# A change to a kernel

A Trainium2 kernel in raw Bass. Each change is traced through the code before it is run; then its result is given, and at the end why.

## The inputs

From the reference program:

~~~python
kernel_name = 'mk_xattn_ffn_d1_seqx_r8_d7d099'
_drawn_inputs = setup_inputs
def setup_inputs(seed: int=0):
    np.random.seed(seed)
    _w = jnp.asarray
    def _rec_inputs():
        import jax
        import jax.numpy as jnp
        _rk = jax.random.key(seed)
        x = 7.22e-05 + 1 * jax.random.normal(jax.random.fold_in(_rk, 1), (64, 64, 256), jnp.float32)
        _lenS = 64 - jax.random.randint(jax.random.fold_in(_rk, 7), (64,), 0, max(1, 64 // 4) + 1, jnp.int32)
        _lenS2 = 64 - jax.random.randint(jax.random.fold_in(_rk, 8), (64,), 0, max(1, 64 // 4) + 1, jnp.int32)
        _ctx_512P = jax.random.normal(jax.random.fold_in(_rk, 11), (64, 16, 64), jnp.float32)
        _ctx_512c = jax.random.dirichlet(jax.random.fold_in(_rk, 511), 0.3 * jnp.ones((16,), jnp.float32), (64, 64))
        _ctx_512t = jnp.einsum('bsk,bkd->bsd', _ctx_512c, _ctx_512P)
        _ctx_512t = _ctx_512t * jax.lax.rsqrt(jnp.mean(jnp.square(_ctx_512t)) + 1e-12) * 0.953939
        ctx_512 = -0.000514642 + 1.00011 * (_ctx_512t + 0.3 * jax.random.normal(jax.random.fold_in(_rk, 611), (64, 64, 64), jnp.float32))
        return (x, ctx_512)
    x, ctx_512 = _rec_inputs()
    def _L0_xattn_setup():
        import jax, jax.numpy as jnp
        import numpy as np
        B, S, E = (2, 256, 256)
        QH, KVH = (32, 8)
        D = E // QH
        G = QH // KVH
        DROPOUT = 1.0
        key = jax.random.key(seed)
        k1, k2, k3 = jax.random.split(key, 3)
        q = jax.random.normal(k1, (B, S, E), dtype=jnp.float32)
        k = jax.random.normal(k2, (B, S, E // G), dtype=jnp.float32)
        v = jax.random.normal(k3, (B, S, E // G), dtype=jnp.float32)
        return {'q': q, 'k': k, 'v': v}
    _L0_xattn_all = _L0_xattn_setup()
    _L0_xattn_in = {k: v for k, v in _L0_xattn_all.items() if k in ()}
    del _L0_xattn_all
    def _L0_ffn_setup():
        import jax, jax.numpy as jnp
        import numpy as np
        HIDDEN = 256
        INTER = 96
        N_EXPERTS = 32
        TOP_K = 8
        key = jax.random.key(seed)
        k = jax.random.split(key, 5)
        s = 1.0 / np.sqrt(HIDDEN)
        return {'hidden_states': jax.random.normal(k[0], (1, 128, HIDDEN), jnp.float32), 'gate_w': jax.random.normal(k[1], (HIDDEN, N_EXPERTS), jnp.float32) * s, 'w_gate': jax.random.normal(k[2], (N_EXPERTS, HIDDEN, INTER), jnp.float32) * s, 'w_up': jax.random.normal(k[3], (N_EXPERTS, HIDDEN, INTER), jnp.float32) * s, 'w_down': jax.random.normal(k[4], (N_EXPERTS, INTER, HIDDEN), jnp.float32) * (1.0 / np.sqrt(INTER))}
    _L0_ffn_all = _L0_ffn_setup()
    _L0_ffn_in = {k: v for k, v in _L0_ffn_all.items() if k in ('gate_w', 'w_gate', 'w_up', 'w_down')}
    del _L0_ffn_all
    return {'x': x, 'ctx_512': ctx_512, 'L0_ffn_gate_w': _L0_ffn_in['gate_w'], 'L0_ffn_w_gate': _L0_ffn_in['w_gate'], 'L0_ffn_w_up': _L0_ffn_in['w_up'], 'L0_ffn_w_down': _L0_ffn_in['w_down']}
def setup_inputs(seed=0):
    import zlib
    import numpy as np
    out = dict(_drawn_inputs(seed))
    spreads = {}
    factors = {}
    for name, (base, spread) in spreads.items():
        noise = np.random.default_rng([zlib.crc32(name.encode()), seed]).standard_normal(out[name].shape)
        drawn = base * np.exp(spread * noise) if base else spread * noise
        out[name] = jnp.asarray(drawn.astype(out[name].dtype))
    for name, factor in factors.items():
        out[name] = (out[name] * factor).astype(out[name].dtype)
    return out
~~~

## The kernel

This version passes the check below. Parts that the changes do not touch are left out, as marked.

~~~python
from contextlib import ExitStack
import numpy as np
import concourse.bass as bass
from concourse import mybir
F32 = mybir.dt.float32
F32R = mybir.dt.float32r
BF16 = mybir.dt.bfloat16
I32 = mybir.dt.int32
U32 = mybir.dt.uint32
ALU = mybir.AluOpType
ACT = mybir.ActivationFunctionType
AX = mybir.AxisListType
P = 128
B, S, E = 64, 64, 256
KV, G, D = 8, 4, 8
T = B * S
NT = T // P
NX, K, I = 32, 8, 96
CAP = 2 * (T * K // NX)
REGION = T + P
NULL = NX * REGION
ROW = E + NX + 1
NB = -(-(T * K // P + NX) // 8) * 8
NS = NB // 2
KEY0 = 1 << 18
EPS = 1e-5
SCALE = float(D) ** -0.5
NACC = 4
VC = D + 1
WG = 4
CONST_COLS = {}
_at = 0
for _name, _width in (("ident", P), ("tri", P), ("gmask", 2), ("ebase", NX), ("key0", NX), ("tok", 2), ("pad", 1),
                      ("tile", NB // P + 1), ("steps", CAP // P), ("ones", P)):
    CONST_COLS[_name] = slice(_at, _at + _width)
    _at += _width
NCONST = _at
NCH = NB // P + 1
def constants():
    c = np.zeros((P, NCONST), np.float32)
# ... lines 41 to 44 left out
    c[:, CONST_COLS["ebase"]] = np.arange(NX) * REGION
    c[:, CONST_COLS["key0"]] = KEY0 - np.arange(NX) * REGION
    c[:, CONST_COLS["tok"]] = p + P * np.arange(2) - 2 * P
    c[:, CONST_COLS["pad"]] = T + p
    c[:, CONST_COLS["tile"]] = p + P * np.arange(NCH)
    c[:, CONST_COLS["steps"]] = P * np.arange(CAP // P)
    c[:, CONST_COLS["ones"]] = 1.0
    return c
class Step:
    def __init__(self, q, r, ring):
        self.q, self.r, self.ring = q, r, ring
    def at(self, d):
        return Step(self.q + (self.r + d) // self.ring, (self.r + d) % self.ring, self.ring)
    @property
    def n(self):
        return self.q * self.ring + self.r
    def within(self, count):
        return not isinstance(self.q, int) or 0 <= self.n < count
def run_frames(eng, frame, ring, first, loop_from, loop_to, last):
    for n in range(first, loop_from):
        frame(Step(n // ring, n % ring, ring))
    with eng.Fori(loop_from // ring, loop_to // ring) as i:
        for k in range(ring):
            frame(Step(i, k, ring))
    for n in range(loop_to, last + 1):
        frame(Step(n // ring, n % ring, ring))
def due(value):
    return not isinstance(value, int) or value > 0
def at_most(value, most):
    return min(value, most) if isinstance(value, int) else value
def settle(eng, turns):
    eng.sem_inc(turns, 1)
def build(nc, x, ctx_in, gate_w, w_gate, w_up, w_down, const, out):
    xf = x.rearrange("b s e -> (b s) e")
    cf = ctx_in.rearrange("b s e -> (b s) e")
    outf = out.rearrange("b s e -> (b s) e")
    table = nc.dram_tensor("table", (NULL + P, ROW), F32, kind="Internal").ap()
    acc = [nc.dram_tensor(f"acc{i}", (T + P, E), F32, kind="Internal").ap() for i in range(NACC)]
    with ExitStack() as stack:
        def sem(name):
            return stack.enter_context(nc.semaphore(name))
        def sems(name, n):
            return [sem(f"{name}{i}") for i in range(n)]
        def allocate(where):
            def sb(name, shape, dt=F32):
                return where.enter_context(nc.sbuf_tensor(name, shape, dt))
            return sb
        sb = allocate(stack)
        con = sb("con", [P, NCONST])
        tri_b = sb("tri_b", [P, P], BF16)
        ones_b = sb("ones_b", [P, P], BF16)
        gw = sb("gw", [P, 2, NX])
        pad_row = sb("pad_row", [P, ROW])
        key_base = sb("key_base", [P, NX])
        w_gu = [sb(f"w_gu_{x}", [P, 2, NX * 2 * I], F32R) for x in ("hi", "lo")]
        stage = [sb(f"stage{i}", [P, 2, WG, 2 * I]) for i in range(2)]
        tile_rows = sb("tile_rows", [1, 2 * NCH * P], I32)
        pad_at = sb("pad_at", [1, NX], I32)
        def cc(name):
            return con[:, CONST_COLS[name]]
        ident = cc("ident")
        phase_a = ExitStack()
        sb = allocate(phase_a)
# ... lines 108 to 155 left out
        values = sb("values", [P, 2, NCH])
        pad_f = sb("pad_f", [P, NX])
        phase_a.close()
        phase_b = ExitStack()
        sb = allocate(phase_b)
        w_dn = [sb(f"w_dn_{x}", [I, NX * E], F32R) for x in ("hi", "lo")]
        rows = [sb(f"rows{i}", [P, 2, ROW]) for i in range(2)]
        x_t = [[sb(f"x_t_{x}{i}", [P, 2, 2, P], F32R) for i in range(2)] for x in ("hi", "lo")]
        gated = [sb(f"gated{i}", [P, 2, I]) for i in range(2)]
        inner = [sb(f"inner{i}", [P, 2, I]) for i in range(2)]
        h_t = [[sb(f"h_t_{x}{i}", [I, 2, P], F32R) for i in range(2)] for x in ("hi", "lo")]
        y = [sb(f"y{i}", [P, 2, E]) for i in range(4)]
        weight = [sb(f"weight{i}", [P, 2]) for i in range(2)]
        tokens = [sb(f"tokens{i}", [P, 2], U32) for i in range(4)]
        phase_b.close()
        phase_c = ExitStack()
        sb = allocate(phase_c)
        CR = 4
        part = [[sb(f"part{i}_{a}", [P, CR * E]) for a in range(NACC)] for i in range(2)]
        phase_c.close()
        psum = stack.enter_context(nc.psum_tensor("psum", [P, 8, 512], F32))
        def bank(n, k=1):
            return psum[:, n:n + k, :].rearrange("p k c -> p (k c)")
        scores_p = [bank(0, 2), bank(2, 2)]
        sub_t_p = bank(4, 2)
        turn_p = bank(6)
        out_p = bank(7)[:, 0:KV * G * VC].rearrange("p (h c) -> p h c", c=VC)
        logits_p = turn_p[:, 0:NX]
        before_p = turn_p[:, 0:NX]
        tile_p = turn_p[:, NX:2 * NX]
        x_t_p = [bank(0), bank(1)]
        gu_p = [bank(2), bank(3)]
        h_t_p = bank(4)
        y_p = [bank(5), bank(6)]
        def key_view(jj, low):
            return k_parts[:, :, jj, low, :].rearrange("t jp (x d) -> t jp x d", d=D)
        def key_source(k, jj):
            return (ctx_t[k][:, 32 * jj:32 * jj + 32].rearrange("t (jp d) -> t jp d", d=D).unsqueeze(2)
                    .broadcast_to([P, 4, 4, D]))
        def query_source(jj):
            return (q_n[:, P * jj:P * jj + P].rearrange("t (n f) -> t n f", f=16).unsqueeze(2)
                    .broadcast_to([P, 8, 2, 16]))
# ... lines 198 to 201 left out
        consts_made = sem("consts_made")
# ... lines 203 to 206 left out
        stage_lo = sem("stage_lo")
# ... lines 208 to 261 left out
        routed = sem("routed")
        table_step = sem("table_step")
        values_made = sem("values_made")
        values_turned = sem("values_turned")
        tiles_known = sem("tiles_known")
        pads_out = sem("pads_out")
        rows_in = sems("rows_in", 2)
        x_turned = sem("x_turned")
        x_hi = sem("x_hi")
        x_lo = sem("x_lo")
        weight_made = sem("weight_made")
        tokens_made = sem("tokens_made")
        gu_made = sem("gu_made")
        gated_made = sem("gated_made")
        inner_made = sem("inner_made")
        h_turned = sem("h_turned")
        h_hi = sem("h_hi")
        h_lo = sem("h_lo")
# ... lines 280 to 286 left out
        NGRP = NX // WG
        block = stack.enter_context(nc.Block())
        @block.sync
        def _(sp):
            sp.dma_start(con[:, :], const).then_inc(consts_in, 16)
            sp.dma_start(gw[:, :, :], gate_w.rearrange("(c p) e -> p c e", p=P)).then_inc(consts_in, 16)
            def load_gate_up(g):
                if due(g - 1):
                    sp.wait_ge(stage_lo, g - 1)
                for c in range(2):
                    for k, w in enumerate((w_gate, w_up)):
                        sp.dma_start(stage[g % 2][:, c, :, k * I:(k + 1) * I],
                                     w[WG * g:WG * g + WG, c * P:(c + 1) * P, :].rearrange("e p i -> p e i")
                                     ).then_inc(stage_in[g % 2], 16)
            def load_front(t):
                k = t.r
                if due(t.n - 1):
                    sp.wait_ge(q_normed, t.n - 1)
                sp.dma_start(x_q[k][:, :], xf[bass.ds(t.n * P, P), :]).then_inc(x_q_in[k], 16)
                if due(t.n - 1):
                    sp.wait_ge(k_lo, t.n - 1)
                sp.dma_start(ctx_t[k][:, :], cf[bass.ds(t.n * P, P), :]).then_inc(ctx_in_s[k], 16)
                if due(t.n - 1):
                    sp.wait_ge(v_copied, t.n - 1)
# ... lines 311 to 314 left out
            def frame(t):
                if t.at(2).within(NT):
                    load_front(t.at(2))
                if t.within(NT):
                    if due(t.n - 1):
                        sp.wait_ge(x1_made, t.n - 1)
                    sp.dma_start(x_r[t.r][:, :], xf[bass.ds(t.n * P, P), :]).then_inc(x_r_in[t.r], 16)
                if t.at(-1).within(NT):
                    u = t.at(-1)
                    sp.wait_ge(x1_made, u.n + 1)
                    sp.dma_start(acc[0][bass.ds(u.n * P, P), :], x1[u.r][:, :]).then_inc(x1_out[u.r], 16)
            frame(Step(-1, 0, 2))
            frame(Step(-1, 1, 2))
# ... lines 328 to 335 left out
            sp.dma_start(acc[0][T:T + P, :], zeros[:, 0:E]).then_inc(zero_out, 16)
            sp.dma_start(table[NULL:NULL + P, :], pad_row[:, :]).then_inc(null_out, 16)
            run_frames(sp, frame, 2, 0, 2, 28, NT)
            def load_down(g):
                if due(NGRP + g - 1):
                    sp.wait_ge(stage_lo, NGRP + g - 1)
                sp.dma_start(stage[g % 2][0:I, :, :, :].rearrange("i c e w -> i (c e w)")[:, 0:WG * E]
                             .rearrange("i (e h) -> i e h", h=E),
                             w_down[WG * g:WG * g + WG, :, :].rearrange("e i h -> i e h")
                             ).then_inc(stage_in[g % 2], 16)
            load_down(0)
            load_down(1)
            for k in range(2):
                sp.wait_ge(sent[k], 16 * K * (NT // 2))
                sp.wait_ge(x1_out[k], 16 * (NT // 2))
            sp.wait_ge(tiles_known, 2)
            with sp.Fori(0, NX) as e:
                at = sp.value_load(pad_at[0:1, bass.ds(e, 1)], min_val=0, max_val=NULL - P)
                sp.dma_start(table[bass.ds(at, P), :], pad_row[:, :]).then_inc(pads_out, 16)
            for g in range(2, NGRP):
                load_down(g)
            sp.wait_ge(pads_out, 16 * NX)
            sp.wait_ge(null_out, 16)
            def load_rows(s):
                if due(s.n - 1):
                    sp.wait_ge(x_turned, s.n - 1)
                if due(s.n - 1):
                    sp.wait_ge(tokens_made, s.n - 1)
                for i in range(2):
                    at = sp.value_load(tile_rows[0:1, bass.ds(s.n * 2 + i, 1)], min_val=0, max_val=NULL)
                    sp.dma_start(rows[s.r % 2][:, i, :], table[bass.ds(at, P), :]).then_inc(rows_in[s.r % 2], 16)
            run_frames(sp, load_rows, 4, 0, 4, NS, NS - 1)
            for a in range(NACC):
                sp.wait_ge(added[a], 16 * NB // NACC)
            sp.wait_ge(zero_out, 16 * (3 * (NACC - 1) + 1))
            chunks = [[a_[0:T, :].rearrange("(p r) e -> p (r e)", p=P)[:, n * CR * E:(n + 1) * CR * E] for a_ in acc]
                      for n in range(T // P // CR)]
# ... lines 373 to 385 left out
                sp.wait_ge(out_done[k], 16 * len(chunks) // 2)
        @block.gpsimd
        def _(pool):
            turns = pool_turns
            pool.memset(zeros[:, :], 0.0).then_inc(pool_ready, 1)
            pool.memset(half[:, :], -0.5).then_inc(pool_ready, 1)
            pool.wait_ge(consts_made, 7)
            pool.memset(pad_row[:, 0:ROW - 1], 0.0).then_inc(pool_ready, 1)
            pool.wait_ge(pool_ready, 3)
            def frame(t):
                if t.within(NT + 1) or t.at(1).within(NT):
                    lo = 0 if t.at(-1).within(NT) else 1
                    hi = 2 if t.at(1).within(NT) else 1
                    if lo < hi:
                        pool.wait_ge(var_made, t.n + 2)
                        if due(t.n + 1):
                            pool.wait_ge(shift_made, t.n + 1)
                        if due(t.n - 1):
                            pool.wait_ge(row_normed, t.n - 1)
                        if due(at_most(t.n + 1, NT)):
                            pool.wait_ge(q_normed, at_most(t.n + 1, NT))
                        pool.tensor_tensor(rstd[:, lo:hi], var_eps[:, lo:hi], half[:, lo:hi],
                                           ALU.pow).then_inc(rstd_made, 1)
                if t.at(-2).within(NT):
                    u = t.at(-2)
                    pool.wait_ge(slots_made, u.n + 1)
                    pool.wait_ge(row_weighted, u.n + 1)
                    pool.wait_ge(row_named, u.n + 1)
                    pool.wait_ge(row_normed, u.n + 1)
                    settle(pool, turns)
                    for k in range(K):
                        pool.indirect_dma_start(out=table[:, :],
                                                out_offset=bass.IndirectOffsetOnAxis(ap=slot[u.r][:, k:k + 1], axis=0),
                                                in_=row[u.r][:, :], in_offset=None).then_inc(sent[u.r], 16)
            run_frames(pool, frame, 2, -1, 2, 30, NT + 1)
            pool.wait_ge(zero_out, 16 * (3 * (NACC - 1) + 1))
            for k in range(2):
                pool.wait_ge(x1_out[k], 16 * (NT // 2))
            def add(s):
                for i in range(2):
                    a = (2 * s.r + i) % NACC
                    if due(16 * (s.q * 2 + s.r // 2)):
                        pool.wait_ge(added[a], 16 * (s.q * 2 + s.r // 2))
                    pool.wait_ge(y_copied, s.n + 1)
                    settle(pool, turns)
                    pool.indirect_dma_start(out=acc[a][:, :],
                                            out_offset=bass.IndirectOffsetOnAxis(ap=tokens[s.r][:, i:i + 1], axis=0),
                                            in_=y[s.r][:, i, :], in_offset=None,
                                            compute_op=ALU.add).then_inc(added[a], 16)
            run_frames(pool, add, 4, 0, 4, NS, NS - 1)
        @block.scalar
        def _(act):
            for g in range(NGRP):
                act.wait_ge(stage_in[g % 2], 64 * (g // 2 + 1))
                wide = slice(WG * 2 * I * g, WG * 2 * I * (g + 1))
                act.copy(w_gu[0][:, :, wide],
                         stage[g % 2][:, :, :, :].rearrange("p c e w -> p c (e w)")).then_inc(stage_hi, 1)
            act.wait_ge(consts_in, 32)
            act.wait_ge(ones_made, 6)
# ... lines 445 to 471 left out
                def probabilities(u):
                    act.wait_ge(sub_turned[u], t.n + 1)
                    if due(t.n):
                        act.wait_ge(attended[u], t.n)
                    act.activation(probs[u][:, :, :].rearrange("p x s -> p (x s)"), sub_t_p,
                                   ACT.Exp, scale=SCALE).then_inc(probs_made[u], 1)
# ... lines 478 to 525 left out
            for g in range(NGRP):
                act.wait_ge(stage_in[g % 2], 16 * 4 * (NGRP // 2) + 16 * (g // 2 + 1))
                act.copy(w_dn[0][:, WG * E * g:WG * E * (g + 1)],
                         stage[g % 2][0:I, :, :, :].rearrange("i c e w -> i (c e w)")[:, 0:WG * E]
                         ).then_inc(stage_hi, 1)
            def frame_b(s):
                f, h, b = s.at(1), s.at(-1), s.at(-2)
                if f.within(NS):
                    act.wait_ge(x_turned, f.n + 1)
                    if due(f.n - 1):
                        act.wait_ge(gu_made, f.n - 1)
                    act.copy(x_t[0][f.r % 2][:, :, :, :].rearrange("p i c t -> p (i c t)"),
                             x_t_p[f.r % 2]).then_inc(x_hi, 1)
                if s.within(NS):
                    act.wait_ge(gu_made, s.n + 1)
                    if due(s.n - 1):
                        act.wait_ge(inner_made, s.n - 1)
                    act.activation(gated[s.r % 2][:, :, :],
                                   gu_p[s.r % 2][:, 0:4 * I].rearrange("p (i w) -> p i w", i=2)[:, :, 0:I],
                                   ACT.Silu).then_inc(gated_made, 1)
                if h.within(NS):
                    act.wait_ge(h_turned, h.n + 1)
                    if due(h.n - 1):
                        act.wait_ge(y_made, h.n - 1)
                    act.copy(h_t[0][h.r % 2][:, :, :].rearrange("i k t -> i (k t)"),
                             h_t_p[0:I, 0:2 * P]).then_inc(h_hi, 1)
                if b.within(NS):
                    act.wait_ge(y_made, b.n + 1)
                    for i in range(2):
                        if due(16 * (b.q * 2 + b.r // 2 - 1)):
                            act.wait_ge(added[(2 * b.r + i) % NACC], 16 * (b.q * 2 + b.r // 2 - 1))
                    act.copy(y[b.r][:, :, :].rearrange("p i e -> p (i e)"), y_p[b.r % 2]).then_inc(y_copied, 1)
            run_frames(act, frame_b, 4, -1, 4, NS - 4, NS + 1)
        @block.vector
        def _(dve):
            turns = dve_turns
            dve.wait_ge(consts_in, 32)
            dve.tensor_copy(tri_b[:, :], cc("tri")).then_inc(consts_made, 1)
            dve.tensor_copy(ones_b[:, :], cc("ones")).then_inc(consts_made, 1)
            dve.tensor_copy(key_base[:, :], cc("key0")).then_inc(consts_made, 1)
            dve.tensor_copy(pad_row[:, ROW - 1:ROW].bitcast(U32), cc("pad")).then_inc(consts_made, 1)
            for k in range(2):
                dve.tensor_copy(row[k][:, ROW - 1:ROW].bitcast(I32), cc("tok")[:, k:k + 1]).then_inc(consts_made, 1)
            dve.memset(stats[:, :, :], 0.0).then_inc(consts_made, 1)
            for k in range(2):
                dve.memset(q_t[k][:, :, S:2 * S].bitcast(F32), 0.0).then_inc(ones_made, 1)
                dve.memset(v_t[k][:, :, :, :], 0.0).then_inc(ones_made, 1)
            dve.wait_ge(ones_made, 4)
            for k in range(2):
                for g in range(2):
                    last = dve.memset(v_t[k][S * g:S * g + S, :, :, VC * g + D:VC * g + VC], 1.0)
                last.then_inc(ones_made, 1)
            for g in range(NGRP):
# ... lines 579 to 581 left out
                dve.tensor_tensor(w_gu[1][:, :, wide], stage[g % 2][:, :, :, :].rearrange("p c e w -> p c (e w)"),
                                  w_gu[0][:, :, wide].bitcast(F32), ALU.subtract).then_inc(stage_lo, 1)
            def frame(t):
                front, rear = t.at(1), t.at(-1)
                def unit_max(u):
                    dve.wait_ge(scored[u], t.n + 1)
                    if due(t.n):
                        dve.wait_ge(sub_made[u], t.n)
                    dve.tensor_reduce(s_max[u][:, :], scores_p[u].rearrange("p (x t) -> p x t", t=S),
                                      AX.X, ALU.max).then_inc(max_made[u], 1)
                def unit_sub(u):
                    dve.wait_ge(max_made[u], t.n + 1)
                    if due(t.n):
                        dve.wait_ge(sub_turned[u], t.n)
                    dve.tensor_tensor(s_sub[u][:, :, :], scores_p[u].rearrange("p (x t) -> p x t", t=S),
                                      s_max[u][:, :].unsqueeze(2).broadcast_to([P, 16, S]),
                                      ALU.subtract).then_inc(sub_made[u], 1)
# ... lines 599 to 609 left out
                if rear.within(NT):
# ... lines 611 to 619 left out
                    dve.tensor_tensor(att[:, :].rearrange("p (h d) -> p h d", d=D), out_p[:, :, 0:D],
                                      inv[:, :].unsqueeze(2).broadcast_to([P, KV * G, D]),
                                      ALU.mult).then_inc(att_made, 1)
                    dve.wait_ge(att_made, rear.n + 1)
                    dve.wait_ge(x_r_in[k], 16 * (rear.q + 1))
# ... lines 625 to 677 left out
                if rear.within(NT):
# ... lines 679 to 719 left out
                    if due(rear.n):
                        dve.wait_ge(key8_made, rear.n)
                    dve.tensor_tensor(key[:, :], key_free[:, :], mask[:, :], ALU.mult).then_inc(key_made, 1)
                    dve.wait_ge(key_made, rear.n + 1)
                    if due(rear.n):
# ... lines 725 to 728 left out
                    dve.tensor_scalar(slot[k][:, :], key8[:, :], -1.0, float(KEY0), ALU.mult,
                                      ALU.add).then_inc(slots_made, 1)
            run_frames(dve, frame, 2, -1, 2, 30, NT)
            steps = [0]
            def then(ins):
                steps[0] += 1
                ins.then_inc(table_step, 1)
                dve.wait_ge(table_step, steps[0])
            dve.wait_ge(base_moved, NT)
            then(dve.tensor_tensor(count[:, :], cc("key0"), key_base[:, :], ALU.subtract))
# ... lines 739 to 743 left out
            then(dve.tensor_tensor_scan(tiles_end[:, :], cc("ones")[:, 0:NX], tiles[:, :], 0.0, ALU.mult, ALU.add))
# ... lines 745 to 755 left out
                                          in1=inside[:, :], op0=ALU.mult, op1=ALU.add))
            then(dve.tensor_scalar(values[:, 1, :], expert[:, :], float(NX - 1), None, ALU.min))
            dve.tensor_tensor(pad_f[:, :], count[:, :], cc("ebase"), ALU.add).then_inc(values_made, 1)
            dve.wait_ge(values_made, 1)
            dve.tensor_copy(pad_at[:, :], pad_f[0:1, :]).then_inc(tiles_known, 1)
            dve.wait_ge(values_turned, 1)
            dve.tensor_copy(tile_rows[:, :], bank(0, 2)[0:1, 0:2 * NCH * P]).then_inc(tiles_known, 1)
            dve.wait_ge(tiles_known, 2)
            dve.tensor_copy(pad_f[0:1, 0:1], pad_f[0:1, 0:1]).then_inc(routed, 1)
            dve.wait_ge(routed, 2)
            for g in range(NGRP):
                if due(NGRP + g + 1):
                    dve.wait_ge(stage_hi, NGRP + g + 1)
                wide = slice(WG * E * g, WG * E * (g + 1))
                dve.tensor_tensor(w_dn[1][:, wide],
                                  stage[g % 2][0:I, :, :, :].rearrange("i c e w -> i (c e w)")[:, 0:WG * E],
                                  w_dn[0][:, wide].bitcast(F32), ALU.subtract).then_inc(stage_lo, 1)
            def frame_b(s):
                f, h = s.at(1), s.at(-1)
                if f.within(NS):
                    dve.wait_ge(x_hi, f.n + 1)
                    dve.tensor_tensor(x_t[1][f.r % 2][:, :, :, :].rearrange("p i c t -> p (i c t)"), x_t_p[f.r % 2],
                                      x_t[0][f.r % 2][:, :, :, :].rearrange("p i c t -> p (i c t)").bitcast(F32),
                                      ALU.subtract).then_inc(x_lo, 1)
                    dve.wait_ge(rows_in[f.r % 2], 32 * (2 * f.q + f.r // 2 + 1))
                    if due(f.n - 1):
                        dve.wait_ge(inner_made, f.n - 1)
                    for i in range(2):
                        at = dve.value_load(tile_rows[0:1, bass.ds(f.n * 2 + (NCH * P + i), 1)], min_val=0,
                                            max_val=NX - 1)
                        last = dve.tensor_copy(weight[f.r % 2][:, i:i + 1],
                                               rows[f.r % 2][:, i, bass.ds(at + E, 1)])
                    last.then_inc(weight_made, 1)
                    for i in range(2):
                        if due(16 * (2 * f.q + f.r // 2 - 1)):
                            dve.wait_ge(added[(2 * f.r + i) % NACC], 16 * (2 * f.q + f.r // 2 - 1))
                    dve.tensor_copy(tokens[f.r][:, :],
                                    rows[f.r % 2][:, :, ROW - 1].bitcast(U32)).then_inc(tokens_made, 1)
                if s.within(NS):
                    dve.wait_ge(gated_made, s.n + 1)
                    dve.wait_ge(weight_made, s.n + 1)
                    if due(s.n - 1):
                        dve.wait_ge(h_turned, s.n - 1)
                    for i in range(2):
                        last = dve.scalar_tensor_tensor(
                            out=inner[s.r % 2][:, i, :], in0=gated[s.r % 2][:, i, :],
                            scalar=weight[s.r % 2][:, i:i + 1],
                            in1=gu_p[s.r % 2][:, 2 * I * i + I:2 * I * (i + 1)], op0=ALU.mult, op1=ALU.mult)
                    last.then_inc(inner_made, 1)
                if h.within(NS):
                    dve.wait_ge(h_hi, h.n + 1)
                    dve.tensor_tensor(h_t[1][h.r % 2][:, :, :].rearrange("i k t -> i (k t)"), h_t_p[0:I, 0:2 * P],
                                      h_t[0][h.r % 2][:, :, :].rearrange("i k t -> i (k t)").bitcast(F32),
                                      ALU.subtract).then_inc(h_lo, 1)
            run_frames(dve, frame_b, 4, -1, 4, NS - 4, NS)
            for n in range(T // P // CR):
                a = part[n % 2]
                dve.wait_ge(part_in[n % 2], 16 * NACC * (n // 2 + 1))
                dve.tensor_tensor(a[0][:, :], a[0][:, :], a[1][:, :], ALU.add).then_inc(half_sum[0], 1)
                dve.tensor_tensor(a[2][:, :], a[2][:, :], a[3][:, :], ALU.add).then_inc(half_sum[1], 1)
                if due(n + 1):
                    dve.wait_ge(half_sum[0], n + 1)
                if due(n + 1):
                    dve.wait_ge(half_sum[1], n + 1)
                dve.tensor_tensor(a[0][:, :], a[0][:, :], a[2][:, :], ALU.add).then_inc(summed, 1)
        @block.tensor
        def _(pe):
            turns = pe_turns
            pe.wait_ge(consts_in, 32)
            pe.wait_ge(consts_made, 7)
            def frame(t):
                front, rear = t.at(1), t.at(-1)
                k = t.r
                def scores(u):
                    pe.wait_ge(k_masked, t.n + 1)
                    pe.wait_ge(q_copied[u], t.n + 1)
# ... lines 832 to 844 left out
                def turn_sub(u):
                    pe.wait_ge(sub_made[u], t.n + 1)
                    if due(t.n + u):
                        pe.wait_ge(probs_made[1 - u], t.n + u)
                    flat = s_sub[u][:, :, :].rearrange("p x t -> p (x t)")
                    for n in range(8):
                        last = pe.transpose(sub_t_p[:, n * P:(n + 1) * P], flat[:, n * P:(n + 1) * P], ident)
                    last.then_inc(sub_turned[u], 1)
# ... lines 853 to 867 left out
                def turn_q(u):
                    if u == 0:
                        pe.wait_ge(q_lo, front.n + 1)
                        if due(rear.n + 1):
                            pe.wait_ge(logits_copied, rear.n + 1)
                    else:
                        pe.wait_ge(q_copied[0], front.n + 1)
                    for n in range(4):
                        last = pe.transpose(turn_p[:, n * P:(n + 1) * P],
                                            q_parts[:, 4 * u + n, :, :, :].rearrange("t jj p f -> t (jj p f)"), ident)
                    last.then_inc(q_turned[u], 1)
# ... lines 879 to 920 left out
                if rear.within(NT):
# ... lines 922 to 926 left out
                    pe.matmul(before_p, tri_b[:, :], mask[:, :], start=True, stop=True)
                    pe.matmul(tile_p, ones_b[:, :], mask[:, :], start=True, stop=True).then_inc(counted, 1)
            run_frames(pe, frame, 2, -1, 2, 30, NT)
            pe.wait_ge(values_made, 1)
            for v in range(2):
                for c in range(NCH):
                    col = (v * NCH + c) * P
                    last = pe.matmul(bank(0, 2)[0:1, col:col + P], values[:, v, c:c + 1], ident, start=True,
                                     stop=True)
            last.then_inc(values_turned, 1)
            pe.wait_ge(values_turned, 1)
            pe.matmul(bank(2)[0:1, 0:1], values[:, 0, 0:1], ident[:, 0:1], start=True, stop=True).then_inc(routed, 1)
            pe.wait_ge(tiles_known, 2)
            def frame_b(s):
                f, h, b = s.at(1), s.at(-1), s.at(-2)
                if f.within(NS):
                    pe.wait_ge(rows_in[f.r % 2], 32 * (2 * f.q + f.r // 2 + 1))
                    if due(f.n - 1):
                        pe.wait_ge(x_lo, f.n - 1)
                    for i in range(2):
                        for c in range(2):
                            last = pe.transpose(x_t_p[f.r % 2][:, (2 * i + c) * P:(2 * i + c + 1) * P],
                                                rows[f.r % 2][:, i, c * P:(c + 1) * P], ident)
                    last.then_inc(x_turned, 1)
                if s.within(NS):
                    pe.wait_ge(x_lo, s.n + 1)
                    if due(s.n - 1):
                        pe.wait_ge(inner_made, s.n - 1)
                    settle(pe, turns)
                    for i in range(2):
                        at = pe.value_load(tile_rows[0:1, bass.ds(s.n * 2 + (NCH * P + i), 1)], min_val=0,
                                           max_val=NX - 1)
                        todo = [(c, xp, wp) for c in range(2) for xp, wp in ((0, 0), (0, 1), (1, 0))]
                        for n, (c, xp, wp) in enumerate(todo):
                            last = pe.matmul(gu_p[s.r % 2][:, 2 * I * i:2 * I * (i + 1)],
                                             x_t[xp][s.r % 2][:, i, c, :],
                                             w_gu[wp][:, c, bass.ds(at * (2 * I), 2 * I)],
                                             start=(n == 0), stop=(n == len(todo) - 1))
                    last.then_inc(gu_made, 1)
                if h.within(NS):
                    pe.wait_ge(inner_made, h.n + 1)
                    if due(h.n):
                        pe.wait_ge(h_lo, h.n)
                    for i in range(2):
                        last = pe.transpose(h_t_p[0:I, i * P:(i + 1) * P], inner[h.r % 2][:, i, :], ident)
                    last.then_inc(h_turned, 1)
                if b.within(NS):
                    pe.wait_ge(h_lo, b.n + 1)
                    if due(b.n - 1):
                        pe.wait_ge(y_copied, b.n - 1)
                    pe.wait_ge(stage_lo, 2 * NGRP)
                    settle(pe, turns)
                    for i in range(2):
                        at = pe.value_load(tile_rows[0:1, bass.ds(b.n * 2 + (NCH * P + i), 1)], min_val=0,
                                           max_val=NX - 1)
                        todo = ((0, 0), (0, 1), (1, 0))
                        for n, (hp, wp) in enumerate(todo):
                            last = pe.matmul(y_p[b.r % 2][:, i * E:(i + 1) * E], h_t[hp][b.r % 2][:, i, :],
                                             w_dn[wp][:, bass.ds(at * E, E)], start=(n == 0), stop=(n == 2))
                    last.then_inc(y_made, 1)
            run_frames(pe, frame_b, 4, -1, 4, NS - 4, NS + 1)
def kernel(x, ctx_512, L0_ffn_gate_w, L0_ffn_w_gate, L0_ffn_w_up, L0_ffn_w_down):
# ... lines 989 to 994 left out
    ins = [nc.dram_tensor(name, a.shape, mybir.dt.from_np(a.dtype), kind="ExternalInput").ap()
           for name, a in arrays.items()]
    out = nc.dram_tensor("out", (B, S, E), F32, kind="ExternalOutput").ap()
# ... lines 998 to 1001 left out
~~~

## The check

Each version is built for the chip and then run in the instruction-level simulator with its race detector on. The run must end, and the outputs must be finite and agree with the reference within bounds. A version can fail by a data race, a semaphore race, a deadlock, NaN or inf, wrong values, a read of memory that it has not written, or a refusal by the build. The simulator fills memory that was never written with NaN and refuses most reads of bytes that still belong to an earlier tile.

## Change 1, to the kernel above

~~~diff
--- before.py
+++ after.py
@@ -31,7 +31,7 @@
 CONST_COLS = {}
 _at = 0
 for _name, _width in (("ident", P), ("tri", P), ("gmask", 2), ("ebase", NX), ("key0", NX), ("tok", 2), ("pad", 1),
-                      ("tile", NB // P + 1), ("steps", CAP // P), ("ones", P)):
+                      ("tile", NB // P + 1), ("steps", CAP // P), ("number", NX), ("ones", P)):
     CONST_COLS[_name] = slice(_at, _at + _width)
     _at += _width
 NCONST = _at
@@ -48,6 +48,7 @@
     c[:, CONST_COLS["pad"]] = T + p
     c[:, CONST_COLS["tile"]] = p + P * np.arange(NCH)
     c[:, CONST_COLS["steps"]] = P * np.arange(CAP // P)
+    c[:, CONST_COLS["number"]] = np.arange(NX)
     c[:, CONST_COLS["ones"]] = 1.0
     return c
 class Step:
@@ -72,6 +73,11 @@
     return not isinstance(value, int) or value > 0
 def at_most(value, most):
     return min(value, most) if isinstance(value, int) else value
+def load_values(nc, engine, values, most):
+    _, registers = nc.values_load_multi_w_load_instructions(
+        values, engines=(engine,), min_val=0, max_val=most,
+        skip_runtime_bounds_check_because="they are clamped as they are computed")
+    return registers
 def settle(eng, turns):
     eng.sem_inc(turns, 1)
 def build(nc, x, ctx_in, gate_w, w_gate, w_up, w_down, const, out):
@@ -98,7 +104,9 @@
         key_base = sb("key_base", [P, NX])
         w_gu = [sb(f"w_gu_{x}", [P, 2, NX * 2 * I], F32R) for x in ("hi", "lo")]
         stage = [sb(f"stage{i}", [P, 2, WG, 2 * I]) for i in range(2)]
-        tile_rows = sb("tile_rows", [1, 2 * NCH * P], I32)
+        tile_rows = sb("tile_rows", [1, NCH * P], I32)
+        tile_experts = sb("tile_experts", [1, 4 + NCH * P], I32)
+        expert_of = sb("expert_of", [P, NCH * P])
         pad_at = sb("pad_at", [1, NX], I32)
         def cc(name):
             return con[:, CONST_COLS[name]]
@@ -159,13 +167,15 @@
         phase_b = ExitStack()
         sb = allocate(phase_b)
         w_dn = [sb(f"w_dn_{x}", [I, NX * E], F32R) for x in ("hi", "lo")]
-        rows = [sb(f"rows{i}", [P, 2, ROW]) for i in range(2)]
+        rows = [stage[i // 2][:, :, :, :].rearrange("p c e w -> p (c e w)")[:, (i % 2) * 2 * ROW:(i % 2 + 1) * 2 * ROW]
+                .rearrange("p (i c) -> p i c", i=2) for i in range(4)]
         x_t = [[sb(f"x_t_{x}{i}", [P, 2, 2, P], F32R) for i in range(2)] for x in ("hi", "lo")]
         gated = [sb(f"gated{i}", [P, 2, I]) for i in range(2)]
         inner = [sb(f"inner{i}", [P, 2, I]) for i in range(2)]
         h_t = [[sb(f"h_t_{x}{i}", [I, 2, P], F32R) for i in range(2)] for x in ("hi", "lo")]
         y = [sb(f"y{i}", [P, 2, E]) for i in range(4)]
         weight = [sb(f"weight{i}", [P, 2]) for i in range(2)]
+        weights = [sb(f"weights{i}", [P, 2, NX]) for i in range(2)]
         tokens = [sb(f"tokens{i}", [P, 2], U32) for i in range(4)]
         phase_b.close()
         phase_c = ExitStack()
@@ -185,7 +195,7 @@
         tile_p = turn_p[:, NX:2 * NX]
         x_t_p = [bank(0), bank(1)]
         gu_p = [bank(2), bank(3)]
-        h_t_p = bank(4)
+        h_t_p = [bank(4), bank(7)]
         y_p = [bank(5), bank(6)]
         def key_view(jj, low):
             return k_parts[:, :, jj, low, :].rearrange("t jp (x d) -> t jp x d", d=D)
@@ -265,11 +275,12 @@
         values_turned = sem("values_turned")
         tiles_known = sem("tiles_known")
         pads_out = sem("pads_out")
-        rows_in = sems("rows_in", 2)
+        rows_in = sems("rows_in", 4)
         x_turned = sem("x_turned")
         x_hi = sem("x_hi")
         x_lo = sem("x_lo")
         weight_made = sem("weight_made")
+        weights_made = sem("weights_made")
         tokens_made = sem("tokens_made")
         gu_made = sem("gu_made")
         gated_made = sem("gated_made")
@@ -348,7 +359,7 @@
             for k in range(2):
                 sp.wait_ge(sent[k], 16 * K * (NT // 2))
                 sp.wait_ge(x1_out[k], 16 * (NT // 2))
-            sp.wait_ge(tiles_known, 2)
+            sp.wait_ge(tiles_known, 4)
             with sp.Fori(0, NX) as e:
                 at = sp.value_load(pad_at[0:1, bass.ds(e, 1)], min_val=0, max_val=NULL - P)
                 sp.dma_start(table[bass.ds(at, P), :], pad_row[:, :]).then_inc(pads_out, 16)
@@ -356,14 +367,17 @@
                 load_down(g)
             sp.wait_ge(pads_out, 16 * NX)
             sp.wait_ge(null_out, 16)
+            sp.wait_ge(stage_lo, 2 * NGRP)
+            at = []
             def load_rows(s):
-                if due(s.n - 1):
-                    sp.wait_ge(x_turned, s.n - 1)
-                if due(s.n - 1):
-                    sp.wait_ge(tokens_made, s.n - 1)
+                if s.r == 0:
+                    at[:] = load_values(nc, mybir.EngineType.SP, tile_rows[0:1, bass.ds(s.n * 2, 8)], NULL)
+                if due(s.n - 3):
+                    sp.wait_ge(x_turned, s.n - 3)
+                if due(s.n - 3):
+                    sp.wait_ge(tokens_made, s.n - 3)
                 for i in range(2):
-                    at = sp.value_load(tile_rows[0:1, bass.ds(s.n * 2 + i, 1)], min_val=0, max_val=NULL)
-                    sp.dma_start(rows[s.r % 2][:, i, :], table[bass.ds(at, P), :]).then_inc(rows_in[s.r % 2], 16)
+                    sp.dma_start(rows[s.r][:, i, :], table[bass.ds(at[2 * s.r + i], P), :]).then_inc(rows_in[s.r], 16)
             run_frames(sp, load_rows, 4, 0, 4, NS, NS - 1)
             for a in range(NACC):
                 sp.wait_ge(added[a], 16 * NB // NACC)
@@ -389,7 +403,7 @@
             turns = pool_turns
             pool.memset(zeros[:, :], 0.0).then_inc(pool_ready, 1)
             pool.memset(half[:, :], -0.5).then_inc(pool_ready, 1)
-            pool.wait_ge(consts_made, 7)
+            pool.wait_ge(consts_made, 8)
             pool.memset(pad_row[:, 0:ROW - 1], 0.0).then_inc(pool_ready, 1)
             pool.wait_ge(pool_ready, 3)
             def frame(t):
@@ -548,7 +562,7 @@
                     if due(h.n - 1):
                         act.wait_ge(y_made, h.n - 1)
                     act.copy(h_t[0][h.r % 2][:, :, :].rearrange("i k t -> i (k t)"),
-                             h_t_p[0:I, 0:2 * P]).then_inc(h_hi, 1)
+                             h_t_p[h.r % 2][0:I, 0:2 * P]).then_inc(h_hi, 1)
                 if b.within(NS):
                     act.wait_ge(y_made, b.n + 1)
                     for i in range(2):
@@ -568,6 +582,8 @@
                 dve.tensor_copy(row[k][:, ROW - 1:ROW].bitcast(I32), cc("tok")[:, k:k + 1]).then_inc(consts_made, 1)
             dve.memset(stats[:, :, :], 0.0).then_inc(consts_made, 1)
             for k in range(2):
+                if k == 0:
+                    dve.memset(tile_experts[:, 0:4], 0).then_inc(consts_made, 1)
                 dve.memset(q_t[k][:, :, S:2 * S].bitcast(F32), 0.0).then_inc(ones_made, 1)
                 dve.memset(v_t[k][:, :, :, :], 0.0).then_inc(ones_made, 1)
             dve.wait_ge(ones_made, 4)
@@ -759,8 +775,10 @@
             dve.wait_ge(values_made, 1)
             dve.tensor_copy(pad_at[:, :], pad_f[0:1, :]).then_inc(tiles_known, 1)
             dve.wait_ge(values_turned, 1)
-            dve.tensor_copy(tile_rows[:, :], bank(0, 2)[0:1, 0:2 * NCH * P]).then_inc(tiles_known, 1)
-            dve.wait_ge(tiles_known, 2)
+            dve.tensor_copy(tile_rows[:, :], bank(0)[0:1, 0:NCH * P]).then_inc(tiles_known, 1)
+            dve.tensor_copy(tile_experts[:, 4:4 + NCH * P], bank(1)[0:1, 0:NCH * P]).then_inc(tiles_known, 1)
+            dve.tensor_copy(expert_of[:, :], bank(1)[:, 0:NCH * P]).then_inc(tiles_known, 1)
+            dve.wait_ge(tiles_known, 4)
             dve.tensor_copy(pad_f[0:1, 0:1], pad_f[0:1, 0:1]).then_inc(routed, 1)
             dve.wait_ge(routed, 2)
             for g in range(NGRP):
@@ -777,20 +795,25 @@
                     dve.tensor_tensor(x_t[1][f.r % 2][:, :, :, :].rearrange("p i c t -> p (i c t)"), x_t_p[f.r % 2],
                                       x_t[0][f.r % 2][:, :, :, :].rearrange("p i c t -> p (i c t)").bitcast(F32),
                                       ALU.subtract).then_inc(x_lo, 1)
-                    dve.wait_ge(rows_in[f.r % 2], 32 * (2 * f.q + f.r // 2 + 1))
+                    dve.wait_ge(rows_in[f.r], 32 * (f.q + 1))
+                    if due(f.n - 1):
+                        dve.wait_ge(weight_made, f.n - 1)
+                    for i in range(2):
+                        last = dve.scalar_tensor_tensor(
+                            out=weights[f.r % 2][:, i, :], in0=cc("number"),
+                            scalar=expert_of[:, bass.ds(f.n * 2 + i, 1)], in1=rows[f.r][:, i, E:E + NX],
+                            op0=ALU.is_equal, op1=ALU.mult)
+                    last.then_inc(weights_made, 1)
+                    dve.wait_ge(weights_made, f.n + 1)
                     if due(f.n - 1):
                         dve.wait_ge(inner_made, f.n - 1)
-                    for i in range(2):
-                        at = dve.value_load(tile_rows[0:1, bass.ds(f.n * 2 + (NCH * P + i), 1)], min_val=0,
-                                            max_val=NX - 1)
-                        last = dve.tensor_copy(weight[f.r % 2][:, i:i + 1],
-                                               rows[f.r % 2][:, i, bass.ds(at + E, 1)])
-                    last.then_inc(weight_made, 1)
+                    dve.tensor_reduce(weight[f.r % 2][:, :], weights[f.r % 2][:, :, :], AX.X,
+                                      ALU.add).then_inc(weight_made, 1)
                     for i in range(2):
                         if due(16 * (2 * f.q + f.r // 2 - 1)):
                             dve.wait_ge(added[(2 * f.r + i) % NACC], 16 * (2 * f.q + f.r // 2 - 1))
                     dve.tensor_copy(tokens[f.r][:, :],
-                                    rows[f.r % 2][:, :, ROW - 1].bitcast(U32)).then_inc(tokens_made, 1)
+                                    rows[f.r][:, :, ROW - 1].bitcast(U32)).then_inc(tokens_made, 1)
                 if s.within(NS):
                     dve.wait_ge(gated_made, s.n + 1)
                     dve.wait_ge(weight_made, s.n + 1)
@@ -804,7 +827,7 @@
                     last.then_inc(inner_made, 1)
                 if h.within(NS):
                     dve.wait_ge(h_hi, h.n + 1)
-                    dve.tensor_tensor(h_t[1][h.r % 2][:, :, :].rearrange("i k t -> i (k t)"), h_t_p[0:I, 0:2 * P],
+                    dve.tensor_tensor(h_t[1][h.r % 2][:, :, :].rearrange("i k t -> i (k t)"), h_t_p[h.r % 2][0:I, 0:2 * P],
                                       h_t[0][h.r % 2][:, :, :].rearrange("i k t -> i (k t)").bitcast(F32),
                                       ALU.subtract).then_inc(h_lo, 1)
             run_frames(dve, frame_b, 4, -1, 4, NS - 4, NS)
@@ -822,7 +845,7 @@
         def _(pe):
             turns = pe_turns
             pe.wait_ge(consts_in, 32)
-            pe.wait_ge(consts_made, 7)
+            pe.wait_ge(consts_made, 8)
             def frame(t):
                 front, rear = t.at(1), t.at(-1)
                 k = t.r
@@ -930,23 +953,26 @@
             pe.wait_ge(values_made, 1)
             for v in range(2):
                 for c in range(NCH):
-                    col = (v * NCH + c) * P
-                    last = pe.matmul(bank(0, 2)[0:1, col:col + P], values[:, v, c:c + 1], ident, start=True,
-                                     stop=True)
+                    last = pe.matmul(bank(v)[:, c * P:(c + 1) * P], values[:, v, c:c + 1].broadcast_to([P, P]), ident,
+                                     start=True, stop=True)
             last.then_inc(values_turned, 1)
             pe.wait_ge(values_turned, 1)
             pe.matmul(bank(2)[0:1, 0:1], values[:, 0, 0:1], ident[:, 0:1], start=True, stop=True).then_inc(routed, 1)
-            pe.wait_ge(tiles_known, 2)
+            pe.wait_ge(tiles_known, 4)
+            expert_at = []
             def frame_b(s):
                 f, h, b = s.at(1), s.at(-1), s.at(-2)
+                if s.r == 0:
+                    expert_at[:] = load_values(nc, mybir.EngineType.PE,
+                                               tile_experts[0:1, bass.ds(s.q * 8, 12)], NX - 1)
                 if f.within(NS):
-                    pe.wait_ge(rows_in[f.r % 2], 32 * (2 * f.q + f.r // 2 + 1))
+                    pe.wait_ge(rows_in[f.r], 32 * (f.q + 1))
                     if due(f.n - 1):
                         pe.wait_ge(x_lo, f.n - 1)
                     for i in range(2):
                         for c in range(2):
                             last = pe.transpose(x_t_p[f.r % 2][:, (2 * i + c) * P:(2 * i + c + 1) * P],
-                                                rows[f.r % 2][:, i, c * P:(c + 1) * P], ident)
+                                                rows[f.r][:, i, c * P:(c + 1) * P], ident)
                     last.then_inc(x_turned, 1)
                 if s.within(NS):
                     pe.wait_ge(x_lo, s.n + 1)
@@ -954,8 +980,7 @@
                         pe.wait_ge(inner_made, s.n - 1)
                     settle(pe, turns)
                     for i in range(2):
-                        at = pe.value_load(tile_rows[0:1, bass.ds(s.n * 2 + (NCH * P + i), 1)], min_val=0,
-                                           max_val=NX - 1)
+                        at = expert_at[4 + 2 * s.r + i]
                         todo = [(c, xp, wp) for c in range(2) for xp, wp in ((0, 0), (0, 1), (1, 0))]
                         for n, (c, xp, wp) in enumerate(todo):
                             last = pe.matmul(gu_p[s.r % 2][:, 2 * I * i:2 * I * (i + 1)],
@@ -965,10 +990,10 @@
                     last.then_inc(gu_made, 1)
                 if h.within(NS):
                     pe.wait_ge(inner_made, h.n + 1)
-                    if due(h.n):
-                        pe.wait_ge(h_lo, h.n)
+                    if due(h.n - 1):
+                        pe.wait_ge(h_lo, h.n - 1)
                     for i in range(2):
-                        last = pe.transpose(h_t_p[0:I, i * P:(i + 1) * P], inner[h.r % 2][:, i, :], ident)
+                        last = pe.transpose(h_t_p[h.r % 2][0:I, i * P:(i + 1) * P], inner[h.r % 2][:, i, :], ident)
                     last.then_inc(h_turned, 1)
                 if b.within(NS):
                     pe.wait_ge(h_lo, b.n + 1)
@@ -977,8 +1002,7 @@
                     pe.wait_ge(stage_lo, 2 * NGRP)
                     settle(pe, turns)
                     for i in range(2):
-                        at = pe.value_load(tile_rows[0:1, bass.ds(b.n * 2 + (NCH * P + i), 1)], min_val=0,
-                                           max_val=NX - 1)
+                        at = expert_at[2 * s.r + i]
                         todo = ((0, 0), (0, 1), (1, 0))
                         for n, (hp, wp) in enumerate(todo):
                             last = pe.matmul(y_p[b.r % 2][:, i * E:(i + 1) * E], h_t[hp][b.r % 2][:, i, :],
~~~

### Trace

1. Hunks in order.
- Constants: new column block `number` = 0..31.
- `load_values`: several registers from one SBUF slice.
- `tile_rows` becomes [1,384]; new `tile_experts` [1,388] I32 and `expert_of` [P,384].
- `rows` becomes four views of `stage`; new `weights` [P,2,32] x2.
- `h_t_p` = banks 4 and 7; four `rows_in`; new `weights_made`.
- SP: `tiles_known` 4, `stage_lo` 16, `load_rows` waits at n-3, eight registers per ring.
- Pool and PE: `consts_made` 8; DVE memsets `tile_experts[:, 0:4]`.
- ACT and DVE read `h_t_p[h.r % 2]`.
- DVE: three copies from banks 0 and 1; weight picked by mask and reduce.
- PE: broadcast matmuls into `bank(v)`, twelve registers per ring, `h_lo` wait at h.n-1.

2. Numbers. T=4096, NB=288, NS=144, NCH=3, ROW=289, NGRP=8. A `stage` row holds 2·4·192=1536 floats. Views `rows` take columns 0:578 and 578:1156, in bounds and disjoint.

3. Space per partition in the outer stack. `con` +128 bytes, `tile_rows` 3072 to 1536, `tile_experts` +1552, `expert_of` +1536: net +1680. Phase B drops 4624 and adds 512. The phase A allocations are left out, so the total cannot be formed; growth is under 2 KiB.

4. Constant counts. `consts_made`: tri, ones, key_base, pad, two row copies, stats give 7, and the new memset gives 8. Pool and PE wait for 8, the full count. `tiles_known`: `pad_at`, `tile_rows`, `tile_experts`, `expert_of` give 4; SP, PE and DVE wait for 4. The two writes of `tile_experts` cover 0:4 and 4:388, disjoint, and PE reads after both waits. Other waiters on `consts_made` may sit in lines left out.

5. Value matmuls. `bank(v)[:, c*128:(c+1)*128]` gets lhsT[k,m]=values[k], so out[m,n]=values[n,v,c]: every partition holds tile c·128+n. Each has `start=True` and nothing accumulates; the Trainium skill, "PSUM — Partial Sum Buffer", says the first flag clears bits, not data. The stationary operand has a free step of 0. The Trainium skill does not say whether that is refused, so it stays an open build risk. DVE reads after `values_turned` 1; the `routed` matmul writes bank 2 meanwhile, a different bank. The first `x_t_p` transposes into banks 0 and 1 follow `pe.wait_ge(tiles_known, 4)`.

6. Is `stage` free when rows land? Last readers are the ACT copy and DVE subtract of `w_dn` group 7. DVE waits `stage_hi` before each subtract, and `stage_lo` reaches 8+8=16 at the end. `sp.wait_ge(stage_lo, 2 * NGRP)` precedes every row DMA, which orders both readers. No cycle arises: all `load_down` calls are issued earlier on SP.

7. SP registers. `run_frames(sp, load_rows, 4, 0, 4, 144, 143)`: frames 0-3, loop q=1..35, empty tail. Each ring loads `tile_rows[8q : 8q+8]`, last 280:288 within 384. Frame r uses `at[2r+i]` = tile 2n+i. `rows_in[r]` gains 32 per use, so `32 * (f.q + 1)` is the full count: f=0 gives 32, f=4 gives 64, f=143 gives 1152 on slot 3.

8. Row slot reuse. The load of step n overwrites step n-4, whose completions bring the counters to n-3. PE transposes are covered by `x_turned` >= n-3, the token copy by `tokens_made` >= n-3. The new reader is the `scalar_tensor_tensor` pair on `rows[f.r][:, i, E:E + NX]`. Is it covered? `dve.wait_ge(weights_made, f.n + 1)` stands before the token copy of the same f, so `tokens_made` for f implies that the pair completed. For n=4: SP waits for 1, which follows `weights_made` 1. The next DMA on a slot also follows the consumers' waits on `rows_in`, so counts cannot be filled by a later load.

9. PE registers. `run_frames(pe, frame_b, 4, -1, 4, 140, 145)`. Frame -1 has q=-1, r=3: no load, and only f=0 is within range, which uses no `expert_at`. At r=0 the load reads `tile_experts[8q : 8q+12]`, so entry j is tile 8q+j-4. Gate/up uses j=4+2r+i, tile 8q+2r+i = 2s+i. Down uses j=2r+i, tile 2(s-2)+i, matching b. For q=0, entries 0-3 are the memset zeros and b is out of range at s=0,1. Frames 140 and 144 reload; the last reads 288:300 of 388, and s=144,145 use j=0..3, tiles 284..287. Values are clamped by `ALU.min` with 31 for all 384 columns.

10. Weight selection. `(number == expert_of[:, 2f+i]) * rows[..., 256:288]`, summed over X into [P,2], equals the old indexed column provided the others are finite. Scattered rows write all of ROW, and pad rows are memset to 0 over 0:288. Could a tile hold unwritten table rows? An expert's region has rows 0..count-1 scattered and 128 pad rows from `count`; any tile starting below `count` ends inside that span, and spare tiles point at values formed in left-out lines. The transposes already read those same rows' first 256 columns. All operands start at partition 0 in SBUF, index at most 287. The pointer scalar has a register offset inside the loop; the Trainium skill does not say whether that builds.

11. DVE ordering. `weights[f%2]` was last read by the reduce of f-2, whose count is f-1: `weight_made` >= f.n-1 closes it. The reduce follows `weights_made` >= f.n+1. `weight[f%2]` was read by inner of f-2, closed by `inner_made` >= f.n-1, and that inner ran in the previous DVE frame, so no self-block. The pair writes disjoint halves and only the last increments; DVE's queue is strict FIFO per "PSUM — Partial Sum Buffer". `expert_of` is read after DVE's own wait on `tiles_known` 4.

12. Banks 4 and 7. The transpose of h overwrites h-2, whose DVE read gives `h_lo`=h-1 and follows `h_hi`, so the ACT read is covered too: h=2 waits 1, h=143 waits 142. Bank 7 was `out_p` in phase A, with DVE as printed reader. The last `att` multiply is followed by `dve.wait_ge(att_made, rear.n + 1)`, then `tiles_known` increments that PE waits on. The last PE writes to `out_p` precede those reads. Any ACT use of bank 7 would lie in left-out lines; the first write (h=1) also follows `inner_made` 2, downstream of ACT's phase B work. ACT and DVE never share a bank at once, because of the `h_hi` wait.

13. `h_t` in SBUF. DVE writes `h_t[1][h%2]` after `h_hi` h+1, and ACT's copy waited `y_made` >= h-1, so the down matmuls of h-2 are finished regardless of the loosened PE wait.

14. Deadlock. SP step n needs DVE f=n-4, which needs rows n-4, `x_hi`, and `added` counts from older steps. The SP and PE waits were loosened; the added ones point backwards.

15. Weighing. No printed line yields a fault. The riskiest new access is the row DMA into `stage`, closed by `sp.wait_ge(stage_lo, 2 * NGRP)` and, for reuse, by `tokens_made` behind the `weights_made` wait. Remaining risk lies in the build: the zero-step stationary operand, the register-offset scalar, the multi-register load across frames, and phase A space. The forecast is a pass, with refusal by the build as the next most likely result.

Verdict before the run: it passes the check (chance of passing: 66 in 100).

### Result

The version passed the check.

## Why change 1 passed

A near version read memory that it had not written, or went out of bounds:

~~~text
RuntimeError: Attempt to read data for sbuf tensor tile_experts (id: 17) accessed memory that's partially uninitialized
~~~

From that version to this one:

~~~diff
--- before.py
+++ after.py
@@ -404,5 +404,5 @@
             pool.memset(zeros[:, :], 0.0).then_inc(pool_ready, 1)
             pool.memset(half[:, :], -0.5).then_inc(pool_ready, 1)
-            pool.wait_ge(consts_made, 7)
+            pool.wait_ge(consts_made, 8)
             pool.memset(pad_row[:, 0:ROW - 1], 0.0).then_inc(pool_ready, 1)
             pool.wait_ge(pool_ready, 3)
@@ -583,4 +583,6 @@
             dve.memset(stats[:, :, :], 0.0).then_inc(consts_made, 1)
             for k in range(2):
+                if k == 0:
+                    dve.memset(tile_experts[:, 0:4], 0).then_inc(consts_made, 1)
                 dve.memset(q_t[k][:, :, S:2 * S].bitcast(F32), 0.0).then_inc(ones_made, 1)
                 dve.memset(v_t[k][:, :, :, :], 0.0).then_inc(ones_made, 1)
@@ -844,5 +846,5 @@
             turns = pe_turns
             pe.wait_ge(consts_in, 32)
-            pe.wait_ge(consts_made, 7)
+            pe.wait_ge(consts_made, 8)
             def frame(t):
                 front, rear = t.at(1), t.at(-1)
~~~

The most fragile place is PE's new register load. At `s.r == 0` it reads `tile_experts[0:1, bass.ds(s.q * 8, 12)]`, and entry j stands for tile 8q+j-4. For q=0 the slice is 0:12, and entries 0 to 3 would belong to tiles -4 to -1. The copy from `bank(1)` fills only `tile_experts[:, 4:4 + NCH * P]`, columns 4:388. No matmul uses the first four values, since `b.within(NS)` is false at s=0 and s=1, but the load still reads them.

`dve.memset(tile_experts[:, 0:4], 0).then_inc(consts_made, 1)` writes those four entries. It is the eighth printed increment, and `pe.wait_ge(consts_made, 8)` orders it before PE's load. Pool's wait rises to 8 as well, so it still asks for the full count.

The near version lacked this memset and stopped with "tile_experts (id: 17) accessed memory that's partially uninitialized". The message names the tensor but not the instruction; change 1 introduces the tensor, so its diff prints every use, and the only reader is PE's load, whose q=0 window 0:12 has 4 of its 12 entries unwritten. The rule comes from the check and the message: a register load's read of unwritten bytes is refused even when the values go unused. Harm on a chip: not run.

Two other risks close in the code: `sp.wait_ge(stage_lo, 2 * NGRP)` frees `stage` for `rows`, and `dve.wait_ge(weights_made, f.n + 1)` completes the masked reads before `tokens_made` rises.

The trace in hindsight. Steps 4 and 9 decided it: the memset covers 0:4, the copy 4:388, and the q=0 load follows both waits. Step 15 ranked the row DMA into `stage` riskiest and did not name the padding of `tile_experts`, where the near version broke. Steps 3, 4, 10 and 12 rested partly on left-out lines: phase A space, other waiters on `consts_made`, spare tiles' row values, ACT's use of bank 7. The pass settles the build doubts: the zero-step stationary operand, the register-offset scalar, the multi-register load and space were all accepted. Their behaviour on a chip: not run.

To carry over. When single-value loads are replaced by one windowed load with an offset for lagging pipeline stages, compute the first and last window and find a writer, ordered by a counted wait, for every entry in it, including padding whose values go unused. A new increment on a shared semaphore also means recounting each wait on it.
